# A change to a kernel

A Trainium2 kernel in raw Bass. Each change is traced through the code before it is run; then its result is given, and at the end why.

## The inputs

From the reference program:

~~~python
kernel_name = 'mk_flamingo_gated_d4_seqx_r8_c29ca9'
~~~

The reference program's inputs, by name, type and shape:

~~~text
x: float32 [16, 56, 256]
ctx_512: float32 [16, 1500, 64]
g_xattn: float32 [4]
g_ffn: float32 [4]
L0_xattn_Wq: float32 [256, 256]
L0_xattn_Wkv_expand: float32 [512, 64]
L0_xattn_Wout: float32 [256, 256]
L0_ffn_Wg: float32 [16, 256]
L0_ffn_W1: float32 [16, 176, 256]
L0_ffn_W2: float32 [16, 256, 176]
L0_ffn_W3: float32 [16, 176, 256]
L0_ffn_W1s: float32 [352, 256]
L0_ffn_W2s: float32 [256, 352]
L0_ffn_W3s: float32 [352, 256]
L1_xattn_Wq: float32 [2048, 256]
L1_xattn_w_kc_q: float32 [16, 128, 192]
L1_xattn_w_kc_kv: float32 [16, 128, 64]
L1_xattn_W_qr: float32 [16, 192, 64]
L1_xattn_W_kr: float32 [16, 64, 64]
L1_xattn_Wo: float32 [256, 2048]
L1_ffn_weight: float8_e4m3fn [256, 256]
L1_ffn_weight_scale: float32 []
L1_ffn_input_scale: bfloat16 []
L2_xattn_Wq: float32 [2048, 256]
L2_xattn_w_kc_q: float32 [16, 128, 192]
L2_xattn_w_kc_kv: float32 [16, 128, 64]
L2_xattn_W_qr: float32 [16, 192, 64]
L2_xattn_W_kr: float32 [16, 64, 64]
L2_xattn_Wo: float32 [256, 2048]
L2_ffn_router_w: float32 [256, 8]
L2_ffn_gate_w: float32 [8, 256, 512]
L2_ffn_up_w: float32 [8, 256, 512]
L2_ffn_down_w: float32 [8, 512, 256]
L3_xattn_Wq: float32 [2048, 256]
L3_xattn_w_kc_q: float32 [16, 128, 192]
L3_xattn_w_kc_kv: float32 [16, 128, 64]
L3_xattn_W_qr: float32 [16, 192, 64]
L3_xattn_W_kr: float32 [16, 64, 64]
L3_xattn_Wo: float32 [256, 2048]
L3_ffn_router_w: float32 [16, 256]
L3_ffn_expert_bias: float32 [16]
L3_ffn_gate_proj: float32 [16, 256, 224]
L3_ffn_up_proj: float32 [16, 256, 224]
L3_ffn_down_proj: float32 [16, 224, 256]
~~~

## The kernel

This version passes the check below. Parts that the changes do not touch are left out, as marked.

~~~python
from contextlib import ExitStack
import numpy as np
import concourse.bass as bass
from concourse import mybir
FP32 = mybir.dt.float32
F32R = mybir.dt.float32r
BF16 = mybir.dt.bfloat16
U8 = mybir.dt.uint8
I32 = mybir.dt.int32
ALU = mybir.AluOpType
ACT = mybir.ActivationFunctionType
AX = mybir.AxisListType
B, S, H, L, D = 16, 56, 256, 1500, 64
NH, K, CQ = 16, 128, 192
T = B * S
NT = T // 128
KC = H // 128
HALF = T // 2
NP = NH // 2
KP = 125
NC = L // KP
SB = 500
NS = L // SB
CG = NC // NS
CQH = CQ // 2
EPS = 1e-5
FP8_MAX = 448.0
HH = NH // 2
# ... lines 29 to 38 left out
class Count:
    def __init__(self, eng, sem):
        self.eng, self.sem, self.n = eng, sem, 0
    def mark(self, ins):
        self.n += 1
        ins.then_inc(self.sem, 1)
    def link(self, ins):
        self.mark(ins)
        self.eng.wait_ge(self.sem, self.n)
# ... lines 48 to 60 left out
        for sem in self.sets[1 - self.turn][:self.used[1 - self.turn]]:
            sp.sem_clear(sem)
class Stage:
    semaphores = None
    def __init__(self, nc, name):
        self.nc, self.name, self.stack, self.started = nc, name, ExitStack(), False
# ... lines 67 to 71 left out
    def sb(self, name, shape, dt=FP32, side=None):
        return self.stack.enter_context(self.nc.sbuf_tensor(f"{self.name}_{name}", shape, dt, side=side))
    def sem(self, name):
        if not self.started:
            self.started = True
            self.semaphores.start()
        return self.semaphores.take()
# ... lines 79 to 82 left out
def keep_running(pe, G, bank, products):
    for _ in range(products):
        pe.matmul(bank[:, 0:128], G["ident"][:, :], G["ident"][:, :], start=True, stop=True)
# ... lines 86 to 112 left out
class Rotation:
# ... lines 114 to 116 left out
        self.G = G
# ... lines 118 to 125 left out
        self.sin_n, self.cos_n, self.sum_n, self.turned, self.hi_t, self.lo_t = (
            st.sem(n) for n in ("sin_n", "cos_n", "sum_n", "turned", "hi_t", "lo_t"))
# ... lines 128 to 144 left out
    def store_turned(self, sp, m):
        sp.wait_ge(self.lo_t, 3 * m + 3)
        u, rows = m % 2, slice(m * 128, m * 128 + 128)
        sp.dma_start(self.G["kvt_hi"][rows, :], self.hi[:, u, :].bitcast(FP32)).then_inc(self.out_t[u], 16)
        sp.dma_start(self.G["kvt_lo"][rows, :], self.lo[:, u, :].bitcast(FP32)).then_inc(self.out_t[u], 16)
# ... lines 150 to 161 left out
    def sums(self, eng, m, e):
        eng.wait_ge(self.cos_n, m + 1)
        if m:
            eng.wait_ge(self.turned, 3 * m)
# ... lines 166 to 168 left out
        eng.tensor_tensor(cr[:, :, :, e], cn[:, :, :, e], cm[:, :, :, 1 - e], ALU.add).then_inc(self.sum_n, 1)
    def bank(self, m, g):
        return self.G["PS"][self.BANKS[(3 * m + g) % 2]]
    def turn(self, pe, m, g):
# ... lines 173 to 178 left out
        last.then_inc(self.turned, 1)
    def turned_highs(self, act, m, g):
        if g == 0 and m >= 2:
            act.wait_ge(self.out_t[m % 2], m // 2 * 32)
        act.wait_ge(self.turned, 3 * m + g + 1)
        act.activation(self.hi[:, m % 2, SB * g:SB * g + SB], self.bank(m, g)[:, 0:SB],
                       ACT.Copy).then_inc(self.hi_t, 1)
    def turned_lows(self, dve, m, g):
        dve.wait_ge(self.hi_t, 3 * m + g + 1)
        o = slice(SB * g, SB * g + SB)
        dve.tensor_tensor(self.lo[:, m % 2, o], self.bank(m, g)[:, 0:SB], self.hi[:, m % 2, o].bitcast(FP32),
                          ALU.subtract).then_inc(self.lo_t, 1)
class FoldWeights:
    def __init__(self, G, st, l, side=None):
# ... lines 193 to 195 left out
        else:
            shapes = {"wqr": [128, HH, CQ], "wkr": [128, HH, D], "wc": [K, NH, CQ] if l == 2 else [CQH, 2, NH, K],
                      "wq": [K, NH, H], "wv": [K, NH, D], "wo": [K, NH, H]}
        self.tiles = {n: st.sb(n, shape, side=side) for n, shape in shapes.items()}
        self.sources = {n: G[f"L{l}_{n}"] for n in shapes}
        self.arrived = {n: G["weights_in"][n] for n in shapes}
        cut = ("wc", "wq", "wo") if l else ()
# ... lines 203 to 207 left out
    def __getitem__(self, n):
        return self.tiles[n]
    def load_piece(self, sp, i):
        n, a, z = self.pieces[i]
        sp.dma_start(self.tiles[n][:, a:z, :], self.sources[n][:, a:z, :]).then_inc(self.arrived[n], 16)
    def load_one(self, sp, name):
        for i, piece in enumerate(self.pieces):
            if piece[0] == name:
                self.load_piece(sp, i)
    def load(self, sp):
        for i in range(len(self.pieces)):
            self.load_piece(sp, i)
# ... lines 220 to 229 stand in the diff
            st.sem(n) for n in ("chain", "var_ready", "sqrt_done", "xn_ready", "tr_done", "copied"))
        with nc.Block() as block:
            @block.sync
            def _(sp):
                Stage.semaphores.clear_earlier(sp)
                if W:
                    W.load(sp)
                    for dst, src in G["ahead"]:
                        sp.dma_start(dst, src).then_inc(G["ahead_in"], 16)
                    for dst, src in G["tables"]:
                        sp.dma_start(dst, src).then_inc(G["tables_in"], 16)
# ... lines 241 to 250 stand in the diff
                dve.wait_ge(sqrt_done, 1)
                c.link(dve.reciprocal(r[:, :], sd[:, :]))
                c.link(dve.tensor_tensor(t[:, :], r[:, :], r[:, :], ALU.mult))
                c.link(dve.tensor_tensor(t[:, :], t[:, :], ve[:, :], ALU.mult))
                c.link(dve.tensor_scalar(t[:, :], t[:, :], -0.5, 1.5, ALU.mult, ALU.add))
                c.link(dve.tensor_tensor(r[:, :], r[:, :], t[:, :], ALU.mult))
                for i in range(NT):
                    dve.tensor_scalar(xn[:, i, :], x[:, i, :], mv[:, i, 0:1], r[:, i:i + 1],
                                      ALU.subtract, ALU.mult).then_inc(xn_ready, 1)
            @block.scalar
            def _(act):
                act.wait_ge(var_ready, 1)
                act.activation(sd[:, :], ve[:, :], ACT.Sqrt).then_inc(sqrt_done, 1)
                for i in range(NT):
                    act.wait_ge(tr_done, i + 1)
                    act.activation(xT[:, :, 128 * i:128 * i + 128],
# ... lines 267 to 273 stand in the diff
                        last = pe.transpose(PS[i][:, 128 * k:128 * k + 128], xn[:, i, 128 * k:128 * k + 128],
                                            ident[:, :])
                    last.then_inc(tr_done, 1)
def fold_small(nc, G, W, A, Bm):
    PS = G["PS"]
    wq, wk, wv, wo = (W[n] for n in ("wq", "wk", "wv", "wo"))
    with Stage(nc, "fold0") as st:
        a_ready, b_ready, a_done, b_done = (st.sem(n) for n in ("a_ready", "b_ready", "a_done", "b_done"))
        with nc.Block() as block:
# ... lines 283 to 302 left out
            def _(act):
                for g in range(4):
                    act.wait_ge(a_ready, g + 1)
                    act.activation(A[:, :, 4 * g:4 * g + 4, :],
                                   PS[g][:, :].rearrange("p (k h d) -> p k h d", k=KC, h=4),
                                   ACT.Copy).then_inc(a_done, 1)
# ... lines 309 to 315 left out
def heads_by_keys(pe, PS, banks, W, n, ready):
    for h in range(4 * n, 4 * n + 4):
        for c in range(2):
            o = (c * 4 + h % 4) * D
            for r in range(2):
                rows = slice(64 * r, 64 * r + 64)
                last = pe.matmul(PS[banks[n + 2 * r]][0:CQH, o:o + D], W["wqr"][rows, h, CQH * c:CQH * c + CQH],
                                 W["wkr"][rows, h, :], start=True, stop=True)
# ... lines 324 to 336 left out
    return last
def queries_by_keys(pe, bank, W, M, g):
    for place in reversed(range(8)):
        k, h = place // 4, 4 * g + place % 4
# ... lines 341 to 353 stand in the diff
                Stage.semaphores.clear_earlier(sp)
            @block.tensor
            def _(pe):
# ... lines 357 to 366 stand in the diff
                    pe.wait_ge(n_done, 4)
                    latents_by_keys(pe, PS[g], W, Nn, g).then_inc(m_ready, 1)
                for g in range(4):
                    pe.wait_ge(m_done, g // 2 + 1)
                    pe.wait_ge(b_done, g + 1)
# ... lines 372 to 382 stand in the diff
                                   ACT.Copy).then_inc(m_done, 1)
                for g in range(4):
                    act.wait_ge(a_ready, g + 1)
                    act.activation(A[:, :, 4 * g:4 * g + 4, :],
                                   PS[4 + g][:, :].rearrange("p (k h d) -> p k h d", k=KC, h=4),
# ... lines 388 to 393 stand in the diff
                                    PS[4 + g][:, :].rearrange("p (h n) -> p h n", h=2)).then_inc(b_done, 1)
class Folding:
    def __init__(self, G, st, W, A, Bm, N, four, two):
        self.PS, self.W, self.A, self.Bm, self.four, self.two = G["PS"], W, A, Bm, four, two
        self.M, self.N = st.sb("M", [K, NH, D]), N
        (self.n_ready, self.n_done, self.m_ready, self.m_done, self.b_ready, self.b_done, self.a_ready, self.a_done) = (
            st.sem(n) for n in ("n_ready", "n_done", "m_ready", "m_done", "b_ready", "b_done", "a_ready", "a_done"))
# ... lines 401 to 404 left out
    def copy_heads(self, act, g):
        act.wait_ge(self.n_ready, 2 * (HALVES.index(g) // 2) + 2)
        act.activation(self.N[:, :, 4 * g:4 * g + 4, :],
                       self.PS[self.four[g]][0:CQH, :].rearrange("p (c h d) -> p c h d", c=2, h=4),
                       ACT.Copy).then_inc(self.n_done, 1)
# ... lines 410 to 414 left out
    def copy_keys(self, act, g):
        act.wait_ge(self.m_ready, g + 1)
        act.activation(self.M[:, 8 * g:8 * g + 8, :], self.PS[self.four[g]][:, :].rearrange("p (h d) -> p h d", h=8),
                       ACT.Copy).then_inc(self.m_done, 1)
    def values(self, pe, g):
        if g == 0:
            self.W.wait(pe, "wv", "wo")
# ... lines 422 to 428 left out
    def copy_values(self, act, g):
        act.wait_ge(self.b_ready, g + 1)
        act.activation(self.Bm[:, 2 * g:2 * g + 2, :],
                       self.PS[self.two[g % 2]][:, :].rearrange("p (h n) -> p h n", h=2), ACT.Copy).then_inc(self.b_done, 1)
# ... lines 433 to 437 left out
    def copy_queries(self, act, g):
        act.wait_ge(self.a_ready, g + 1)
        act.activation(self.A[:, :, 4 * g:4 * g + 4, :],
                       self.PS[self.four[g]][:, :].rearrange("p (k h d) -> p k h d", k=KC, h=4),
                       ACT.Copy).then_inc(self.a_done, 1)
QUERY_GROUPS = [(2 * m + o, e) for e in range(2) for m in range(NP // 2) for o in range(2)]
HALF_STORES = NP // 2 * 16
def queries(nc, G, l, A, q_all):
    PS, xT = G["PS"], G["xT"]
    with Stage(nc, f"q{l}") as st:
        q_ready, hi_done, lo_done = (st.sem(n) for n in ("q_ready", "hi_done", "lo_done"))
# ... lines 449 to 509 left out
def rotated_queries(nc, G, Q, N, q_all):
    PS, xT = G["PS"], G["xT"]
# ... lines 512 to 610 left out
def short_queries(nc, G, A, q):
    PS, xT = G["PS"], G["xT"]
# ... lines 613 to 646 left out
def attend_short(nc, G, rot, q, ctxT):
    PS, ident, k0, v0, mask = G["PS"], G["ident"], G["k0"], G["v0"], G["mask"]
# ... lines 649 to 799 left out
def attend_long(nc, G, l, ctxT):
    PS = G["PS"]
    with Stage(nc, f"att{l}") as st:
        kh, q, top, nm, nmh, eye = (G[n] for n in ("kh", "qt", "top", "nm", "nmh", "eye"))
# ... lines 804 to 843 left out
        with nc.Block() as block:
            @block.sync
            def _(sp):
# ... lines 847 to 850 left out
                def load_rest(b):
                    s = b % 2
                    for e in range(2):
                        rows = slice(64 * e, 64 * e + 64)
# ... lines 855 to 861 left out
                def shifts(b):
                    s = b % 2
                    sp.wait_ge(high_done, b + 1)
                    for e, odd, t, side in ((0, 0, 0, 0), (0, 1, 0, 1), (1, 0, 3, 1), (1, 1, 4, 0)):
                        n, row = 4 - odd, side * NT + t
# ... lines 867 to 907 left out
            def _(pe):
                def products(s, u, e):
                    rows, keys = slice(64 * e, 64 * e + 64), slice(KP * u, KP * u + KP)
# ... lines 911 to 925 left out
                def maxima(bank, s, n, half):
                    t, c, rows = n // NS, n % NS, slice(64 * half, 64 * half + 64)
# ... lines 928 to 1109 left out
                pool.tensor_copy(eye[:, :], G["ident"][0:64, 0:64]).then_inc(ones, 1)
# ... lines 1111 to 1141 left out
def decode_weights(dve, G, c, st):
    wi, wm, wv = st.sb("wi", [128, KC, H], I32), st.sb("wm", [128, KC, H], I32), st.sb("wv", [128, KC, H])
# ... lines 1144 to 1159 left out
def project_out(nc, G, l, Bm, ctxT, W=None):
    PS, x, xT, xn, ident = G["PS"], G["x"], G["xT"], G["xn"], G["ident"]
    routed = l != 1
    wr = G[f"wr{l}"] if routed else None
    E = wr.shape[2] if routed else 0
    with Stage(nc, f"out{l}") as st:
        stats, mv = st.sb("stats", [128, NT, 6]), st.sb("mv", [128, NT, 2])
        ve, sd, r, t2 = (st.sb(n, [128, NT]) for n in ("ve", "sd", "r", "t"))
        o_ready, x_done, chain, var_ready, sqrt_done, xn_ready, tr_done, copied = (
# ... lines 1169 to 1245 left out
class Routing:
    STEPS = (1, 2, 4, 8)
    def __init__(self, G, st, E, top, kind, rows):
        self.G, self.E, self.top, self.kind, self.rows = G, E, top, kind, rows
# ... lines 1250 to 1253 left out
        self.cleared, self.to_exp, self.exp_done, self.chain, self.comb_ready, self.tr_ready, self.tr_copied, self.stored = (
            st.sem(n) for n in ("cleared", "to_exp", "exp_done", "chain", "comb_ready", "tr_ready", "tr_copied", "stored"))
    BANKS = (4, 5)
    def clear(self, pool):
        for i in range(2):
            pool.memset(self.run[i][:, :, 0:8], 0.0).then_inc(self.cleared, 1)
        E, rows = self.E, self.rows
        if rows > E:
            pool.memset(self.comb[:, :, E:E + 2], 1.0).then_inc(self.cleared, 1)
            pool.memset(self.comb[:, :, E + 2:rows], 0.0).then_inc(self.cleared, 1)
    def choose(self, dve):
        E, lg, e, gt, key, run, z = self.E, self.lg, self.e, self.gt, self.key, self.run, self.z
# ... lines 1266 to 1276 left out
        dve.wait_ge(self.chain, c.n)
        dve.tensor_tensor(e[:, :, :], lg[:, :, :], each(self.largest[:, :, 0:1]), ALU.subtract).then_inc(self.to_exp, 1)
        least = each(self.largest[:, :, self.top - 1:self.top])
        dve.wait_ge(self.cleared, 4 if self.rows > E else 2)
# ... lines 1281 to 1296 left out
        c.link(dve.reciprocal(z[:, :], z[:, :]))
        dve.tensor_tensor(self.comb[:, :, 0:E], key[:, :, :], each(z[:, :].unsqueeze(2)),
# ... lines 1299 to 1302 left out
    def turn(self, pe):
        pe.wait_ge(self.cleared, 4 if self.rows > self.E else 2)
        pe.wait_ge(self.comb_ready, 1)
        for t in range(NT):
            last = pe.transpose(self.G["PS"][self.BANKS[t // 4]][0:self.rows, t % 4 * 128:t % 4 * 128 + 128],
                                self.comb[:, t, :], self.G["ident"][:, :])
            if t in (3, NT - 1):
                last.then_inc(self.tr_ready, 1)
    def copy_turned(self, act):
        for g, (a, b) in enumerate(((0, 512), (512, T))):
            act.wait_ge(self.tr_ready, g + 1)
            act.activation(self.combT[:, a:b], self.G["PS"][self.BANKS[g]][0:self.rows, 0:b - a],
                           ACT.Copy).then_inc(self.tr_copied, 1)
    def store(self, sp):
        sp.wait_ge(self.tr_copied, 2)
        E, rows = self.E, self.rows
# ... lines 1319 to 1325 stand in the diff
    with Stage(nc, f"moe{l}") as st:
        raw = st.sb("raw", [128, 2, GU + H])
        w = st.sb("w", [128, 2, 2, GU + H], F32R)
        xs = st.sb("xs", [128, 2, KC, T], F32R)
        cb = st.sb("cb", [128, 2, T])
# ... lines 1331 to 1334 left out
            h = st.sb("h", [128, 2, 2, 2, HALF], F32R)
        oT = G["xn"][:, :, :].rearrange("p t h -> p (t h)").rearrange("p (k n) -> p k n", k=KC)
        w_in = [st.sem(f"w_in{s}") for s in range(2)]
        cb_in = [st.sem(f"cb_in{s}") for s in range(2)]
        x_high, x_split, gu_high, gu_split, d_high, d_split = (
# ... lines 1340 to 1346 stand in the diff
            chunk(0, 0, True, True)
            chunk(0, 1, False, True)
            done = (chunks - 1) // 2
            with eng.Fori(1, done) as i:
                for s in range(2):
                    chunk(i, s, False, True)
            for c in range(2 * done, chunks):
                chunk(done, c % 2, False, c < chunks - 1)
        def following(i, s):
            return (i, 1) if s == 0 else (i + 1, 0)
        with nc.Block() as block:
            @block.sync
            def _(sp):
                Stage.semaphores.clear_earlier(sp)
                def weights_of(c, s):
                    of = [(c * groups + g) // groups_per_expert for g in range(groups)]
                    cut = of.count(of[0]) * group_rows
# ... lines 1364 to 1429 left out
            def _(act):
                def gu_part(i, s):
                    act.wait_ge(w_in[s], i * 16 + 16)
                    act.activation(w[:, s, 0, 0:GU], raw[:, s, 0:GU], ACT.Copy).then_inc(gu_high, 1)
                def d_part(i, s):
                    act.activation(w[:, s, 0, GU:], raw[:, s, GU:], ACT.Copy).then_inc(d_high, 1)
                def chunk(i, s, first, more):
                    c = 2 * i + s
                    for e in range(2):
                        n = 2 * c + e
                        act.wait_ge(gu_ready, n + 1)
                        act.activation(sg[:, e, :], PS[2 * e][:, 0:HALF], ACT.Silu).then_inc(silu_done, 1)
# ... lines 1442 to 1448 left out
                        act.activation(h[:, s, 0, e, :], hf[:, e, :], ACT.Copy).then_inc(h_high, 1)
                act.activation(xs[:, 0], xT[:, :, :], ACT.Copy).then_inc(x_high, 1)
# ... lines 1451 to 1455 left out
                act.wait_ge(d_done, chunks)
                for e in range(2):
                    act.activation(oT[:, 0, HALF * e:HALF * e + HALF], PS[4 + e][:, 0:HALF],
                                   ACT.Copy).then_inc(o_copied, 1)
            @block.gpsimd
            def _(pool):
                def chunk(i, s, first, more):
                    pool.wait_ge(cb_in[s], i * 32 + 32)
                    for e in range(2):
                        n = 2 * (2 * i + s) + e
                        pool.wait_ge(silu_done, n + 1)
# ... lines 1467 to 1471 left out
            def _(dve):
                def gu_part(c, s):
                    dve.wait_ge(gu_high, c + 1)
                    dve.tensor_tensor(w[:, s, 1, 0:GU], raw[:, s, 0:GU], w[:, s, 0, 0:GU].bitcast(FP32),
                                      ALU.subtract).then_inc(gu_split, 1)
                def d_part(c, s):
                    dve.wait_ge(d_high, c + 1)
                    dve.tensor_tensor(w[:, s, 1, GU:], raw[:, s, GU:], w[:, s, 0, GU:].bitcast(FP32),
                                      ALU.subtract).then_inc(d_split, 1)
                def chunk(i, s, first, more):
                    c = 2 * i + s
                    for e in range(2):
# ... lines 1484 to 1490 left out
                        dve.tensor_tensor(h[:, s, 1, e, :], hf[:, e, :], h[:, s, 0, e, :].bitcast(FP32),
                                          ALU.subtract).then_inc(h_split, 1)
                routing.choose(dve)
                gu_part(0, 0)
                dve.wait_ge(x_high, 1)
                dve.tensor_tensor(xs[:, 1], xT[:, :, :], xs[:, 0].bitcast(FP32), ALU.subtract).then_inc(x_split, 1)
                d_part(0, 0)
                emit(dve, chunk)
                dve.wait_ge(d_done, chunks)
                for e in range(2):
                    dve.tensor_copy(oT[:, 1, HALF * e:HALF * e + HALF], PS[6 + e][:, 0:HALF]).then_inc(o_copied, 1)
                for t in range(NT):
# ... lines 1503 to 1509 stand in the diff
    with Stage(nc, "sort") as st:
        before, tables, xn = G["count"], G["sort"], G["xn"]
        all_ones = st.sb("all_ones", [128, 128])
        v, z, eq, key = (st.sb("v", [128, NT, E1]), st.sb("z", [128, NT]), st.sb("eq", [128, NT, E1]),
                         st.sb("key", [128, NT]))
        mask = st.sb("mask", [128, NT + 1, E1])
        over, tiles = st.sb("over", [128, E1, NT]), st.sb("tiles", [128, E1])
        sums, begin = st.sb("sums", [128, E1, E1]), st.sb("begin", [128, E1])
        pos, slot, slot_at = st.sb("pos", [128, NT, E1]), st.sb("slot", [128, NT]), st.sb("slot_at", [128, NT], I32)
# ... lines 1519 to 1522 left out
        wu, wd = st.sb("wu", [128, RINGW, DOWN]), st.sb("wd", [128, RINGW, EXPERT - DOWN])
        sg, h = st.sb("sg", [128, 2, I1]), st.sb("h", [128, 2, I1])
        y, yr = st.sb("y", [128, 2, H]), xn
        xr, zeros = yr, y[:, 0, :]
# ... lines 1527 to 1535 stand in the diff
        NEXT_WEIGHTS = {2: "wv", 4: "wo", 7: "wq"}
        N = wu[0:CQH, RINGW - 1, :].rearrange("p (c h d) -> p c h d", c=2, h=NH)
        fold = Folding(G, st, W, A, Bm, N, (*GATES, *UPS), YS)
        first = tables[:, 0:E1]
# ... lines 1540 to 1542 left out
        with nc.Block() as block:
            @block.sync
            def _(sp):
# ... lines 1546 to 1552 left out
                def load_weights(i, ring, tile, arrived, a, z):
                    at = sp.value_load(of_at[0:1, i:i + 1], min_val=0, max_val=(E1 - 1) * 128)
                    sp.dma_start(tile[:, i % ring, :], G["L2_experts"][bass.ds(at, 128), a:z]).then_inc(arrived[i % ring], 16)
                def load_ups(i):
                    if i >= RINGW:
                        sp.wait_ge(up_done, i - RINGW + 1)
                    load_weights(i, RINGW, wu, wu_in, 0, DOWN)
                def load_downs(i):
                    if i >= RINGW:
                        sp.wait_ge(y_ready, i - RINGW + 1)
                    load_weights(i, RINGW, wd, wd_in, DOWN, EXPERT)
                def load_rows(i):
                    if i >= RINGX:
                        sp.wait_ge(x_turned, i - RINGX + 1)
                    sp.dma_start(xr[:, i % RINGX, :], G["sorted_x"][128 * i:128 * i + 128, :]).then_inc(x_in[i % RINGX], 16)
                def store(i):
                    sp.wait_ge(y_copied, i + 1)
# ... lines 1570 to 1574 left out
                sp.wait_ge(scattered, 16 * NT)
# ... lines 1576 to 1654 left out
            def _(act):
                act.activation(v[:, :, :], PS[7][:, 0:NT * E1].rearrange("p (t e) -> p t e", t=NT), ACT.Exp,
                               scale=-1.0).then_inc(exp_done, 1)
                def copy_x(i):
                    act.wait_ge(x_turned, i + 1)
                    if i >= 2:
                        act.wait_ge(up_done, i - 1)
                    o = i % 2 * KC * 128
                    act.activation(xt[:, i % 2], PS[XT][:, o:o + KC * 128].rearrange("p (k n) -> p k n", k=KC),
                                   ACT.Copy).then_inc(x_copied, 1)
# ... lines 1665 to 1669 left out
                for i in range(TILES):
                    act.wait_ge(up_done, i + 1)
                    if i >= 2:
                        act.wait_ge(h_done, i - 1)
                    act.activation(sg[:, i % 2, :], PS[GATES[i % 2]][:, 0:I1], ACT.Silu).then_inc(silu_done, 1)
# ... lines 1675 to 1681 left out
            def _(dve):
# ... lines 1683 to 1702 left out
                c.link(dve.tensor_tensor(pos[:, :, :], PS[0][:, 0:NT * E1].rearrange("p (t e) -> p t e", t=NT),
                                         begin[:, :].unsqueeze(1).broadcast_to(wide), ALU.add))
                c.link(dve.tensor_tensor(pos[:, :, :], pos[:, :, :], mask[:, 0:NT, :], ALU.mult))
                c.link(dve.tensor_reduce(slot[:, :], pos[:, :, :], AX.X, ALU.add))
                dve.tensor_copy(slot_at[:, :], slot[:, :]).then_inc(slots_ready, 1)
# ... lines 1708 to 1710 left out
                c.link(dve.tensor_reduce(of[:, :], past[:, :, :], AX.X, ALU.add))
                dve.tensor_scalar(of_at[:, :], of[:, :], 128.0, None, ALU.mult).then_inc(tiles_ready, 1)
                def copy_y(i):
                    dve.wait_ge(y_ready, i + 1)
                    if i >= 2:
                        dve.wait_ge(y_out[i % 2], 16 * (i // 2))
                    dve.tensor_copy(y[:, i % 2, :], PS[YS[i % 2]][:, 0:H]).then_inc(y_copied, 1)
                for i in range(TILES):
                    dve.wait_ge(silu_done, i + 1)
                    if i >= 2:
                        dve.wait_ge(y_ready, i - 1)
                    dve.tensor_tensor(h[:, i % 2, :], PS[UPS[i % 2]][:, 0:I1], sg[:, i % 2, :], ALU.mult
                                      ).then_inc(h_done, 1)
                    if i:
# ... lines 1725 to 1733 stand in the diff
                pool.memset(all_ones[:, :], 1.0).then_inc(constants, 1)
                pool.wait_ge(slots_ready, 1)
                pool.wait_ge(cleared, 16)
                for t in range(NT):
                    pool.indirect_dma_start(G["sorted_x"], bass.IndirectOffsetOnAxis(slot_at[:, t:t + 1], 0),
                                            xn[:, t, :], None).then_inc(scattered, 16)
                for u in range(2):
# ... lines 1741 to 1747 stand in the diff
    with Stage(nc, "fp8") as st:
        y, q = xT, st.sb("q", [128, KC, T], BF16)
        step = xn[:, :, :].rearrange("p t h -> p (t h)").rearrange("p (k n) -> p k n", k=KC)
        stats, mv = st.sb("stats", [128, NT, 6]), st.sb("mv", [128, NT, 2])
        ve, sd, r, t2 = (st.sb(n, [128, NT]) for n in ("ve", "sd", "r", "t"))
        chain, q_ready, o_ready, x_done, var_ready, sqrt_done, xn_ready, tr_done, copied = (
            st.sem(n) for n in ("chain", "q_ready", "o_ready", "x_done", "var_ready", "sqrt_done", "xn_ready",
                                "tr_done", "copied"))
        n_ready, n_done, b_ready, b_done, a_ready, a_high, a_done = (
            st.sem(n) for n in ("n_ready", "n_done", "b_ready", "b_done", "a_ready", "a_high", "a_done"))
# ... lines 1758 to 1763 left out
        with nc.Block() as block:
# ... lines 1765 to 1768 left out
            def _(pe):
# ... lines 1770 to 1788 left out
                def turn(t):
                    pe.wait_ge(xn_ready, t + 1)
# ... lines 1791 to 1793 left out
                    last.then_inc(tr_done, 1)
# ... lines 1795 to 1800 left out
                W.wait(pe, "wv", "wo")
# ... lines 1802 to 1808 left out
                pe.wait_ge(x_done, NT)
# ... lines 1810 to 1814 left out
            def _(dve):
# ... lines 1816 to 1849 left out
                for t in range(NT):
                    dve.tensor_scalar(xn[:, t, :], x[:, t, :], mv[:, t, 0:1], r[:, t:t + 1],
                                      ALU.subtract, ALU.mult).then_inc(xn_ready, 1)
# ... lines 1853 to 1855 left out
            def _(act):
                def highs(h):
                    act.wait_ge(a_ready, h + 1)
                    act.activation(Q[:, 0, h, :, :], of_head(h).rearrange("p (k q) -> p k q", k=KC),
                                   ACT.Copy).then_inc(a_high, 1)
                for n, g in enumerate(HALVES):
                    act.wait_ge(n_ready, 2 * (n // 2) + 2)
                    act.activation(N[:, :, 4 * g:4 * g + 4, :],
                                   PS[g][0:CQH, :].rearrange("p (c h d) -> p c h d", c=2, h=4),
                                   ACT.Copy).then_inc(n_done, 1)
                for h in range(4):
                    highs(h)
                for g in range(4):
                    act.wait_ge(b_ready, g + 1)
                    act.activation(Bm[:, 2 * g:2 * g + 2, :], PS[g][:, :].rearrange("p (h n) -> p h n", h=2),
                                   ACT.Copy).then_inc(b_done, 1)
                for h in (4, 5):
                    highs(h)
                act.wait_ge(var_ready, 1)
                act.activation(sd[:, :], ve[:, :], ACT.Sqrt).then_inc(sqrt_done, 1)
                for h in (6, 7):
                    highs(h)
                for t in range(NT):
                    act.wait_ge(tr_done, bank_of(t))
                    act.activation(xT[:, :, 128 * t:128 * t + 128],
                                   of_tile(t).rearrange("p (k n) -> p k n", k=KC), ACT.Copy).then_inc(copied, 1)
# ... lines 1882 to 1892 left out
CHUNKS = {0: 25, 3: 28}
def program(nc, G, out):
    with ExitStack() as stack:
        def sb(name, shape, dt=FP32):
            return stack.enter_context(nc.sbuf_tensor(name, shape, dt))
# ... lines 1898 to 1901 left out
        G["sorted_x"], G["sorted_y"] = (nc.dram_tensor(f"sorted_{n}", [TILES * 128, H], FP32, kind="Internal").ap()
                                        for n in "xy")
        G["rs"] = nc.dram_tensor("rs_rows", [2 * B, HALF], FP32, kind="Internal").ap()
        G["q"] = nc.dram_tensor("q_rows", [B, 128, NH * S], FP32, kind="Internal").ap()
        G["x"], G["xT"] = sb("x", [128, NT, H]), sb("xT", [128, KC, T])
        G["xn"] = sb("xn", [128, NT, H])
        for l, E in ((0, 16), (2, E1), (3, 16)):
            G[f"wr{l}"] = sb(f"wr{l}", [128, KC, E])
# ... lines 1910 to 1919 left out
        G["ahead_in"] = stack.enter_context(nc.semaphore("ahead_in"))
        G["tables_in"] = stack.enter_context(nc.semaphore("tables_in"))
        G["ident"], G["gate"], G["tanh"] = sb("ident", [128, 128]), sb("gate", [128, 8]), sb("tanh", [128, 8])
        G["PS"] = Banks(stack.enter_context(nc.psum_tensor("banks", [128, 8 * 512], FP32)))
# ... lines 1924 to 1930 stand in the diff
        G["kvn_out"] = stack.enter_context(nc.semaphore("kvn_out"))
        G["kvt_out"] = [stack.enter_context(nc.semaphore(f"kvt_out{u}")) for u in range(2)]
        for l in range(4):
            attention(nc, G, l)
        feed_forward(nc, G, 3, None)
        with Stage(nc, "store") as st:
            stored = st.sem("stored")
            with nc.Block() as block:
                @block.sync
                def _(sp):
# ... lines 1941 to 1953 stand in the diff
        if l == 0:
            G["k0"], G["v0"] = keep.sb("k0", [128, B // 2, 2 * S]), keep.sb("v0", [128, B // 2, 2 * D])
            G["mask"] = keep.sb("mask", [128, NT, S])
            rot = Rotation(G, keep)
# ... lines 1958 to 1960 left out
        else:
            G["kh"], G["qt"] = keep.sb("kh", [128, 4, L], F32R), keep.sb("qt", [128, 4, NH * S], F32R)
            G["top"], G["nm"] = keep.sb("top", [128, 2, NT, NS]), keep.sb("nm", [64, 2, 128], F32R)
            G["nmh"], G["eye"] = keep.sb("nmh", [2 * NT, 2, 64], F32R), keep.sb("eye", [64, 64], F32R)
        with Stage(nc, f"mats{l}") as st:
            if l == 2:
                Q, N = st.sb("Q", [128, 2, NH, KC, CQ], F32R), st.sb("N", [CQH, 2, NH, D])
            else:
                A = st.sb("A", [128, KC, NH, D])
            if l == 2:
                quantised_linear(nc, G, G["W2"], Q, N, Bm)
                G["weights2"].close()
            else:
# ... lines 1974 to 1985 stand in the diff
                with Stage(nc, f"ctx{l}") as ctx:
                    ctxT = ctx.sb("ctxT", [128, NP, T])
                    attend_short(nc, G, rot, q, ctxT)
                    project_out(nc, G, l, Bm, ctxT)
            else:
# ... lines 1991 to 1993 left out
                else:
                    queries(nc, G, l, A, q_all)
        if l:
            with Stage(nc, f"ctx{l}") as st:
                ctxT = st.sb("ctxT", [128, NP, T])
                attend_long(nc, G, l, ctxT)
                if l == 1:
                    early = Stage(nc, "weights2")
                    G["weights2"] = early.stack
                    G["W2"] = FoldWeights(G, early, 2, "right")
                project_out(nc, G, l, Bm, ctxT, G["W2"] if l == 1 else None)
# ... lines 2005 to 2010 left out
def laid_out(i):
# ... lines 2012 to 2026 left out
    row = np.arange(NH * S).reshape(NT, 128).T % S
# ... lines 2028 to 2064 left out
    def rows(m, parts):
# ... lines 2066 to 2080 left out
    arrays, G = {}, {}
    for name, a in laid_out({k: np.asarray(v) for k, v in inputs.items()}).items():
        arrays[f"{name}_dram"] = a
        G[name] = nc.dram_tensor(f"{name}_dram", a.shape, mybir.dt.from_np(a.dtype), kind="ExternalInput").ap()
# ... lines 2085 to 2088 left out
~~~

## The check

Each version is built for the chip and then run in the instruction-level simulator with its race detector on. The run must end, and the outputs must be finite and agree with the reference within bounds. A version can fail by a data race, a semaphore race, a deadlock, NaN or inf, wrong values, a read of memory that it has not written, or a refusal by the build. The simulator fills memory that was never written with NaN and refuses most reads of bytes that still belong to an earlier tile. The race detector takes semaphore waits and drains, with what follows from them, as order. Queue order serves between TensorE's matmuls and transposes, except in the row-tile case below; on another engine it does not order a compute instruction's write after an earlier compute instruction's read, whatever the distance. It also counts as data races, when nothing orders them, two engines on one PSUM bank and 32-partition quadrant, reads included; two matmuls from different row tiles of one tiling mode into one bank and quadrant; and two Pool instructions in which different Q7 cores both read or both write the same 16 partitions, the cores being counted from each operand's start partition. A wait on an engine's compute instruction covers its earlier compute instructions. Most reads of SBUF or PSUM bytes last written under another tensor's name are refused, padding included.

## Change 1, to the kernel above

~~~diff
--- before.py
+++ after.py
@@ -220,10 +220,12 @@
     def wait(self, pe, *names):
         for n in names or self.tiles:
             pe.wait_ge(self.arrived[n], self.expected[n])
-def normalise(nc, G, name, W=None, products=0):
+def normalise(nc, G, name, W=None, stats=None):
     x, xT, PS, ident = G["x"], G["xT"], G["PS"], G["ident"]
     with Stage(nc, name) as st:
-        stats, mv = st.sb("stats", [128, NT, 6]), st.sb("mv", [128, NT, 2])
+        taken, mv = stats is not None, st.sb("mv", [128, NT, 2])
+        if not taken:
+            stats = st.sb("stats", [128, NT, 6])
         ve, sd, r, t = (st.sb(n, [128, NT]) for n in ("ve", "sd", "r", "t"))
         xn = G["xn"]
         chain, var_ready, sqrt_done, xn_ready, tr_done, copied = (
@@ -241,10 +243,12 @@
             @block.vector
             def _(dve):
                 c = Count(dve, chain)
+                if not taken:
+                    for i in range(NT):
+                        c.mark(dve.bn_stats(stats[:, i, :], x[:, i, :]))
                 for i in range(NT):
-                    c.mark(dve.bn_stats(stats[:, i, :], x[:, i, :]))
-                for i in range(NT):
-                    dve.wait_ge(chain, i + 1)
+                    if not taken:
+                        dve.wait_ge(chain, i + 1)
                     c.mark(dve.bn_aggr(mv[:, i, :], stats[:, i, :]))
                 dve.wait_ge(chain, c.n)
                 dve.tensor_scalar(ve[:, :], mv[:, :, 1], EPS, None, ALU.add).then_inc(var_ready, 1)
@@ -267,7 +271,6 @@
                                    PS[i][:, 0:256].rearrange("p (k n) -> p k n", k=KC), ACT.Copy).then_inc(copied, 1)
             @block.tensor
             def _(pe):
-                keep_running(pe, G, PS[NT], products)
                 for i in range(NT):
                     pe.wait_ge(xn_ready, i + 1)
                     for k in range(KC):
@@ -341,13 +344,19 @@
         out, hs = place_of(place, h)
         last = pe.matmul(bank[:, out], W["wq"][:, h, 128 * k:128 * k + 128], one_row(M[:, hs, :]), start=True, stop=True)
     return last
-def fold_latent(nc, G, l, W, A, Bm):
-    PS = G["PS"]
+def normalise_and_fold(nc, G, l, W, A, Bm, stats):
+    PS, x, xn, xT, ident = G["PS"], G["x"], G["xn"], G["xT"], G["ident"]
     wv, wo = W["wv"], W["wo"]
     with Stage(nc, f"fold{l}") as st:
         M, Nn = st.sb("M", [K, NH, D]), st.sb("N", [CQH, 2, NH, D])
+        mv = st.sb("mv", [128, NT, 2])
+        ve, sd, r, t = (st.sb(n, [128, NT]) for n in ("ve", "sd", "r", "t"))
+        chain, var_ready, sqrt_done, xn_ready, tr_done, copied = (
+            st.sem(n) for n in ("chain", "var_ready", "sqrt_done", "xn_ready", "tr_done", "copied"))
         n_ready, b_ready, m_ready, a_ready = (st.sem(n) for n in ("n_ready", "b_ready", "m_ready", "a_ready"))
         n_done, b_done, m_done, a_done = (st.sem(n) for n in ("n_done", "b_done", "m_done", "a_done"))
+        def turned(i):
+            return PS[4 + i // 2][:, i % 2 * H:i % 2 * H + H]
         with nc.Block() as block:
             @block.sync
             def _(sp):
@@ -357,10 +366,16 @@
                 W.wait(pe)
                 for n in range(2):
                     heads_by_keys(pe, PS, range(4), W, n, n_ready)
+                for i in range(NT):
+                    pe.wait_ge(xn_ready, i + 1)
+                    for k in range(KC):
+                        last = pe.transpose(turned(i)[:, 128 * k:128 * k + 128], xn[:, i, 128 * k:128 * k + 128], ident[:, :])
+                    last.then_inc(tr_done, 1)
                 for g in range(4):
+                    pe.wait_ge(copied, min(2 * g + 2, NT))
                     for h in (2 * g, 2 * g + HH, 2 * g + 1, 2 * g + 1 + HH):
-                        o, r = h % 2 * H, h // HH * 64
-                        last = pe.matmul(PS[4 + g][r:r + 64, o:o + H], wv[:, h, :], wo[:, h, :],
+                        o, row = h % 2 * H, h // HH * 64
+                        last = pe.matmul(PS[4 + g][row:row + 64, o:o + H], wv[:, h, :], wo[:, h, :],
                                          start=True, stop=True)
                     last.then_inc(b_ready, 1)
                 for g in range(2):
@@ -372,11 +387,17 @@
                     queries_by_keys(pe, PS[4 + g], W, M, g).then_inc(a_ready, 1)
             @block.scalar
             def _(act):
+                act.wait_ge(var_ready, 1)
+                act.activation(sd[:, :], ve[:, :], ACT.Sqrt).then_inc(sqrt_done, 1)
                 for n, g in enumerate(HALVES):
                     act.wait_ge(n_ready, 2 * (n // 2) + 2)
                     act.activation(Nn[:, :, 4 * g:4 * g + 4, :],
                                    PS[g][0:CQH, :].rearrange("p (c h d) -> p c h d", c=2, h=4),
                                    ACT.Copy).then_inc(n_done, 1)
+                for i in range(NT):
+                    act.wait_ge(tr_done, i + 1)
+                    act.activation(xT[:, :, 128 * i:128 * i + 128], turned(i).rearrange("p (k n) -> p k n", k=KC),
+                                   ACT.Copy).then_inc(copied, 1)
                 for g in range(2):
                     act.wait_ge(m_ready, g + 1)
                     act.activation(M[:, 8 * g:8 * g + 8, :], PS[g][:, :].rearrange("p (h d) -> p h d", h=8),
@@ -388,6 +409,20 @@
                                    ACT.Copy).then_inc(a_done, 1)
             @block.vector
             def _(dve):
+                c = Count(dve, chain)
+                for i in range(NT):
+                    c.mark(dve.bn_aggr(mv[:, i, :], stats[:, i, :]))
+                dve.wait_ge(chain, c.n)
+                dve.tensor_scalar(ve[:, :], mv[:, :, 1], EPS, None, ALU.add).then_inc(var_ready, 1)
+                dve.wait_ge(sqrt_done, 1)
+                c.link(dve.reciprocal(r[:, :], sd[:, :]))
+                c.link(dve.tensor_tensor(t[:, :], r[:, :], r[:, :], ALU.mult))
+                c.link(dve.tensor_tensor(t[:, :], t[:, :], ve[:, :], ALU.mult))
+                c.link(dve.tensor_scalar(t[:, :], t[:, :], -0.5, 1.5, ALU.mult, ALU.add))
+                c.link(dve.tensor_tensor(r[:, :], r[:, :], t[:, :], ALU.mult))
+                for i in range(NT):
+                    dve.tensor_scalar(xn[:, i, :], x[:, i, :], mv[:, i, 0:1], r[:, i:i + 1],
+                                      ALU.subtract, ALU.mult).then_inc(xn_ready, 1)
                 for g in range(4):
                     dve.wait_ge(b_ready, g + 1)
                     dve.tensor_copy(Bm[:, 2 * g:2 * g + 2, :],
@@ -1319,7 +1354,7 @@
         for a, z in ((0, E), (E, rows)) if rows > E else ((0, E // 2), (E // 2, E)):
             sp.dma_start(self.G["comb"][a:z, :], self.combT[a:z, :]).then_inc(self.stored, 16)
         sp.wait_ge(self.stored, 32)
-def experts(nc, G, l, routing, chunks, group_rows, groups_per_expert, W):
+def experts(nc, G, l, routing, chunks, group_rows, groups_per_expert, W, stats):
     PS, xT, x, ident = G["PS"], G["xT"], G["x"], G["ident"]
     GU = 2 * KC * 128
     groups = 128 // group_rows
@@ -1340,7 +1375,7 @@
             st.sem(n) for n in ("x_high", "x_split", "gu_high", "gu_split", "d_high", "d_split"))
         gu_ready, silu_done, comb_done, h_made, h_high, h_split, d_done = (
             st.sem(n) for n in ("gu_ready", "silu_done", "comb_done", "h_made", "h_high", "h_split", "d_done"))
-        o_copied, tr_ready, x_done = (st.sem(n) for n in ("o_copied", "tr_ready", "x_done"))
+        o_copied, tr_ready, x_done, described = (st.sem(n) for n in ("o_copied", "tr_ready", "x_done", "described"))
         w_dram = G[f"L{l}_experts"]
         routing = Routing(G, st, *routing)
         def emit(eng, chunk):
@@ -1503,7 +1538,13 @@
                     dve.wait_ge(tr_ready, t + 1)
                     dve.scalar_tensor_tensor(x[:, t, :], PS[t % 4][:, 0:H], G["tanh"][:, 4 + l:5 + l], x[:, t, :],
                                              ALU.mult, ALU.add).then_inc(x_done, 1)
-def sorted_experts(nc, G, W, A, Bm):
+                    if W and t:
+                        dve.wait_ge(x_done, t)
+                        dve.bn_stats(stats[:, t - 1, :], x[:, t - 1, :]).then_inc(described, 1)
+                if W:
+                    dve.wait_ge(x_done, NT)
+                    dve.bn_stats(stats[:, NT - 1, :], x[:, NT - 1, :]).then_inc(described, 1)
+def sorted_experts(nc, G, W, stats, A, Bm):
     PS, xT, x, ident = G["PS"], G["xT"], G["x"], G["ident"]
     RINGW, RINGX = 3, 4
     XT, GATES, UPS, YS = 0, (1, 2), (3, 4), (5, 6)
@@ -1527,9 +1568,9 @@
         zeroed, cleared, constants, exp_done, chain, masked, counted, slots_ready, tiles_ready = (
             st.sem(n) for n in ("zeroed", "cleared", "constants", "exp_done", "chain", "masked",
                                 "counted", "slots_ready", "tiles_ready"))
-        x_turned, x_copied, up_done, silu_done, h_done, y_ready, y_copied, x_done = (
+        x_turned, x_copied, up_done, silu_done, h_done, y_ready, y_copied, x_done, described = (
             st.sem(n) for n in ("x_turned", "x_copied", "up_done", "silu_done", "h_done", "y_ready",
-                                "y_copied", "x_done"))
+                                "y_copied", "x_done", "described"))
         x_in, wu_in, wd_in, y_out = ([st.sem(f"{n}{i}") for i in range(m)] for n, m in (
             ("x_in", RINGX), ("wu_in", RINGW), ("wd_in", RINGW), ("y_out", 2)))
         scattered, y_back = G["scattered"], G["y_back"]
@@ -1725,9 +1766,11 @@
                         copy_y(i - 1)
                 copy_y(TILES - 1)
                 for t in range(NT):
-                    dve.wait_ge(y_back, 16 * NT)
+                    dve.wait_ge(y_back[t], 16)
                     dve.scalar_tensor_tensor(x[:, t, :], yr[:, t, :], scale[:, t:t + 1], x[:, t, :],
                                              ALU.mult, ALU.add).then_inc(x_done, 1)
+                    dve.wait_ge(x_done, t + 1)
+                    dve.bn_stats(stats[:, t, :], x[:, t, :]).then_inc(described, 1)
             @block.gpsimd
             def _(pool):
                 pool.memset(zeros, 0.0).then_inc(zeroed, 1)
@@ -1741,7 +1784,7 @@
                     pool.wait_ge(y_out[u], 16 * ((TILES + 1 - u) // 2))
                 for t in range(NT):
                     pool.indirect_dma_start(yr[:, t, :], None, G["sorted_y"],
-                                            bass.IndirectOffsetOnAxis(slot_at[:, t:t + 1], 0)).then_inc(y_back, 16)
+                                            bass.IndirectOffsetOnAxis(slot_at[:, t:t + 1], 0)).then_inc(y_back[t], 16)
 def quantised_linear(nc, G, W, Q, N, Bm):
     PS, xT, x, xn, ident = G["PS"], G["xT"], G["x"], G["xn"], G["ident"]
     wq, wqr, wkr, wv, wo, wc = (W[n] for n in ("wq", "wqr", "wkr", "wv", "wo", "wc"))
@@ -1924,7 +1967,8 @@
         Stage.semaphores = Semaphores(nc, stack)
         G["qk_in"] = [stack.enter_context(nc.semaphore(f"qk_in{s}")) for s in range(4)]
         G["q_out"] = [stack.enter_context(nc.semaphore(f"q_out{e}")) for e in range(2)]
-        G["scattered"], G["y_back"] = (stack.enter_context(nc.semaphore(n)) for n in ("scattered", "y_back"))
+        G["scattered"] = stack.enter_context(nc.semaphore("scattered"))
+        G["y_back"] = [stack.enter_context(nc.semaphore(f"y_back{t}")) for t in range(NT)]
         weights = ("wq", "wk", "wqr", "wkr", "wc", "wv", "wo")
         G["weights_in"] = {n: stack.enter_context(nc.semaphore(f"{n}_in")) for n in weights}
         G["weights_expected"] = dict.fromkeys(weights, 0)
@@ -1941,13 +1985,13 @@
                     Stage.semaphores.clear_earlier(sp)
                     sp.dma_start(out, G["x"][:, :, :]).then_inc(stored, 16)
                     sp.wait_ge(stored, 16)
-def feed_forward(nc, G, l, W, A=None, Bm=None):
+def feed_forward(nc, G, l, W, stats=None, A=None, Bm=None):
     if l == 2:
-        sorted_experts(nc, G, W, A, Bm)
+        sorted_experts(nc, G, W, stats, A, Bm)
     else:
         E, top, kind, rows, width = MOE[l]
         group_rows = np.gcd(width, 128).item()
-        experts(nc, G, l, (E, top, kind, rows), CHUNKS[l], group_rows, width // group_rows, W)
+        experts(nc, G, l, (E, top, kind, rows), CHUNKS[l], group_rows, width // group_rows, W, stats)
 def attention(nc, G, l):
     with Stage(nc, f"keep{l}") as keep:
         Bm = keep.sb("B", [128, NP, H])
@@ -1974,12 +2018,15 @@
                 with Stage(nc, f"weights{l}") as weights:
                     W = FoldWeights(G, weights, l)
                     if l:
-                        feed_forward(nc, G, l - 1, W, *((A, Bm) if l == 3 else ()))
-                    normalise(nc, G, f"norma{l}", None if l else W, 8 if l == 1 else 0)
+                        stats = weights.sb("stats", [128, NT, 6])
+                        feed_forward(nc, G, l - 1, W, stats, *((A, Bm) if l == 3 else ()))
                     if l == 0:
+                        normalise(nc, G, f"norma{l}", W)
                         fold_small(nc, G, W, A, Bm)
                     elif l == 1:
-                        fold_latent(nc, G, l, W, A, Bm)
+                        normalise_and_fold(nc, G, l, W, A, Bm, stats)
+                    else:
+                        normalise(nc, G, f"norma{l}", None, stats)
             if l == 0:
                 q = st.sb("q", [128, B // 2, NH, S])
                 short_queries(nc, G, A, q)
~~~

### Trace

1. The hunks, in order.
- `normalise`: `products` goes and `stats` comes. With a given tile it skips `bn_stats` and the waits `chain >= i + 1`.
- `normalise`, PE: `keep_running` on `PS[NT]` (bank 7) is removed.
- `fold_latent` becomes `normalise_and_fold`, with new tiles `mv, ve, sd, r, t`, six more semaphores, and `turned(i)` on banks 4 to 7.
- Its PE block gains the transposes and `pe.wait_ge(copied, min(2 * g + 2, NT))`; `r` is renamed `row`.
- Its ACT block gains the Sqrt and seven copies into `xT`.
- Its DVE block gains the normalising chain before the `Bm` copies.
- `experts`: new `stats` argument, semaphore `described`, and `bn_stats` trailing the x update by one tile.
- `sorted_experts`: new `stats`, `described`, a list `y_back[t]`, and `bn_stats` after each update.
- `program`: `y_back` becomes seven semaphores.
- `feed_forward` and `attention`: `stats` is allocated in the `weights{l}` stage and passed on.

2. Arguments. `feed_forward(nc, G, l - 1, W, stats, *((A, Bm) if l == 3 else ()))` matches `feed_forward(nc, G, l, W, stats=None, A=None, Bm=None)`. `sorted_experts(nc, G, W, stats, A, Bm)` matches its new definition. The last call, `feed_forward(nc, G, 3, None)`, leaves `W` as None, so `if W and t` and `if W` keep `bn_stats` off the missing tile. The printed members of `FoldWeights` include `__getitem__`; part of the class is left out, and `normalise` already uses `if W:` in the same sense.

3. Is `stats` written in full before `bn_aggr` reads it? In `experts`, t = 0 updates `x[:, 0]` only. At t = 1 the update is followed by `dve.wait_ge(x_done, 1)` and `bn_stats` of tile 0. At t = 6 tile 5 is described. After the loop `x_done >= 7` precedes tile 6. All seven slices are written under the same tensor name. `x_done` comes from DVE itself in order, so a value of t covers tile t-1. Nothing waits on `described`, so the read in the next stage rests on the end of the block. How the block ends is not printed; the old `normalise` likewise read x there with no wait on `x_done`. That is not proof, and the verdict need not lean on it.

4. `y_back`. Each gather does `.then_inc(y_back[t], 16)`, and DVE waits `y_back[t] >= 16` before using `yr[:, t, :]`. One DMA per semaphore, full count 16: this is the form that the Trainium skill's DMA page asks for, where only the full increment says that the data landed. `sorted_experts` runs once, for l = 2, so no stale count is met. The following `dve.wait_ge(x_done, t + 1)` orders the update before `bn_stats`.

5. The DVE chain in the fold. Seven marks put `chain` at 7, and `dve.wait_ge(chain, c.n)` waits for 7 before `ve`. `var_ready` releases the ACT Sqrt, `sqrt_done` releases the reciprocal. Five `link` calls order each in-place step. `xn` is then written tile by tile with `xn_ready` going from 1 to 7. Operands are SBUF and legal for the engine. There is no circular wait: PE needs `xn_ready`, which needs only the Sqrt, and that Sqrt is the first ACT instruction.

6. Banks of the transposes. `turned(i)` is `PS[4 + i // 2][:, i % 2 * H:i % 2 * H + H]` with H = 256. Tiles 0 and 1 share bank 4, tiles 2 and 3 bank 5, tiles 4 and 5 bank 6, and tile 6 has bank 7 alone. In the old `normalise` each tile had its own bank, `PS[i]`, so a wait per tile was enough there. Is it enough with two tiles in one bank?

7. Trip i = 0 on PE: wait `xn_ready >= 1`, two transposes into bank 4 columns 0:128 and 128:256, the second incrementing `tr_done` to 1. Trip i = 1: wait `xn_ready >= 2`, two transposes into bank 4 columns 256:512, `tr_done` to 2. Between these trips PE waits for nothing that ACT raises; `copied` is first waited on after the whole transpose loop.

8. ACT side: after the four `Nn` copies, which wait on `n_ready`, trip i = 0 waits `tr_done >= 1` and reads bank 4 columns 0:256 on all 128 partitions. That wait covers the transposes of tile 0 and PE's earlier work, but not those of tile 1. So PE's writes for tile 1 and ACT's read for tile 0 fall on one bank and all four quadrants with no order either way.

9. Could another chain order them? For ACT's copy 0 to precede tile 1, `xn_ready = 2` would have to depend on `copied`; DVE's chain depends on ACT only through `sqrt_done`, raised before any copy. For tile 1 to precede copy 0, one of ACT's earlier waits would have to imply `tr_done >= 2`; they are `var_ready` and `n_ready`, both independent of the transposes, the latter coming from `heads_by_keys` earlier on PE. Neither chain exists. The `Nn` copies may make ACT late in practice, but lateness is not a wait.

10. The columns are disjoint, 0:256 against 256:512. The Trainium skill's PSUM page says a collision goes by bank and quadrant, at disjoint columns too, and the check counts it the same way. Tiles 2 with 3 and 4 with 5 repeat it in banks 5 and 6. Tile 6, alone in bank 7, is free of it. By contrast, the copies in `quantised_linear` wait with `bank_of(t)` rather than `t + 1`.

11. Remaining places. The value products wait for `copied` 2, 4, 6 and 7 for g = 0 to 3, so each bank 4+g is fully read before it is overwritten. The `Bm` copies wait on `b_ready`, and the later queries on `b_done`. Banks 0 to 3 keep their `n_done` and `m_done` waits, and removing `keep_running` leaves no orphan wait. The growth in SBUF is a few hundred bytes per partition. The semaphore total depends on lines left out.

12. Weighing. The transfers of `stats` and `y_back` look sound, and no printed line suggests a build refusal or deadlock. The unordered PE write and ACT read on banks 4, 5 and 6 in `normalise_and_fold` exist on every schedule, because no semaphore path joins them. The forecast is a data race by PSUM bank conflict, met first at bank 4 between the copy of tile 0 and the transposes of tile 1.

Verdict before the run: it fails with a data race (chance of passing: 4 in 100).

### Result

The version failed with a data race.

~~~text
PsumBankConflict: PSUM bank conflict (core 0): Activation READ(banks) and the earlier PE WRITE(banks) both use PSUM bank 4, partitions 0-31, and nothing orders them: the earlier instruction is PE instruction #1359 and engine Activation is only synchronized with PE instructions through #1357.
Prior Instruction I-2508 :  PE Matmult out=[dt.float32@banks_set+2432:[[4096, 128], [1, 128]]] in=[dt.float32@ident_set:[[128, 128], [1, 128]], dt.float32@xn_set+384:[[1792, 128], [1, 128]]] start_tensor_calc=True stop_tensor_calc=True is_transpose=True tile_size=(128, 128) tile_position=(0, 0)  update:S[set0_4]++1
Current Instruction I-2631 : ACT Activation wait:S[set0_4]>=1 out=[dt.float32@xT_set:[[1792, 128], [896, 2], [1, 128]]] in=[dt.float32@banks_set+2048:[[4096, 128], [1, 256]], 0, 1, 0] func=ActivationFunctionType.Copy  update:S[set0_5]++1
~~~

## Trying a fix

Step 8 found this: Activation's copy of tile 0 (offset 2048) waits `S[set0_4]>=1`, covering PE through #1357; PE #1359 (offset 2432) finishes tile 1 in bank 4. Each copy must wait for every transpose of its bank: counts 2, 2, 4, 4, 6, 6, 7.

~~~diff
--- before.py
+++ after.py
@@ -396,5 +396,5 @@
                                    ACT.Copy).then_inc(n_done, 1)
                 for i in range(NT):
-                    act.wait_ge(tr_done, i + 1)
+                    act.wait_ge(tr_done, min(i // 2 * 2 + 2, NT))
                     act.activation(xT[:, :, 128 * i:128 * i + 128], turned(i).rearrange("p (k n) -> p k n", k=KC),
                                    ACT.Copy).then_inc(copied, 1)
~~~

The copies from banks 4, 5 and 6 now start after the transposes of both of a bank's tiles, and bank 7 waits for 7. PE raises all seven counts before it first waits for `copied`, so no circular wait arises, and the value products still wait for both copies. No tile or semaphore is added. What remains is a later fault in layers not yet reached, such as the seven `y_back` semaphores or the carried `stats`; both read as sound. Chance of passing: 90 in 100.

The patched version passed the check.

The run confirms that waiting for the last transpose of each bank is enough for the check; the patched version was not run on a chip. The patch cures the fault in banks 4, 5 and 6 and keeps one copy and one `copied` count per tile. The try's "must" is too strict: a wait by PE on `copied` between the transposes of a bank's first and second tile would order the pair too, though that form was not run. No other printed place needs the same mend.

## Why change 1 failed

PSUM accesses by two engines are kept apart by bank and 32-partition quadrant, not by column: the check counts them so, and the Trainium skill's PSUM page states the rule. Before the change, `normalise` gave each tile its own bank, `PS[i]`, so a wait for the tile's own transposes also covered every pending write to that bank.

A chip is exposed too: the PSUM page says that such an overlap raises `PSUM_COLLISION` and gives colliding readers mostly wrong data. Whether the two accesses would overlap in time there is not run.

The trace in hindsight. The forecast was right, and by the cause that the message names. Steps 6 to 9 decide it and hold. Step 3 left the end of the block open, and step 11 the semaphore total. The failing run built and reached the fold, and the patched version passed with the `stats` and `y_back` lines untouched, which settles both doubts for the check. No second fault was named.

To carry over. When results that had a PSUM bank each are packed into one bank, check that each access by another engine is ordered, before or after, against every write into the same bank and quadrant, since a wait for its own columns alone can leave a bank conflict.
